# Two-layer GNN block: raw-engine kernel with in-tile edge deduplication and scatter-add, windowed one-hot node aggregation, and a lagged dense stage

A Trainium2 kernel in raw Bass, reviewed for correctness before it was run.

## The reference

~~~python
import numpy as np
import jax
import jax.numpy as jnp
def _softmax(x, axis=-1):
    return jax.nn.softmax(x, axis=axis)
def _gelu(x):
    return jax.nn.gelu(x, approximate=True)
def _silu(x):
    return jax.nn.silu(x)
def _sigmoid(x):
    return jax.nn.sigmoid(x)
def _layernorm(x, axis=-1, eps=1e-05):
    m = jnp.mean(x, axis=axis, keepdims=True)
    v = jnp.var(x, axis=axis, keepdims=True)
    return (x - m) / jnp.sqrt(v + eps)
def _scatter_add(tgt, idx, src, axis=0):
    return tgt.at[idx].add(src)
def _segment_sum(src, seg, n):
    return jax.ops.segment_sum(src, seg, n)
kernel_name = 'mk_gnn_resnorm_d2_gnn_r8_ea535e'
def setup_inputs(seed: int=0):
    np.random.seed(seed)
    _w = jnp.asarray
    def _rec_inputs():
        import jax
        import jax.numpy as jnp
        _gk = jax.random.key(seed)
        x = -0.0003713 + 1 * jax.random.normal(jax.random.fold_in(_gk, 1), (12500, 256), jnp.float32)
        _s = jax.random.randint(jax.random.fold_in(_gk, 2), (100000,), 0, 12500, jnp.int32)
        _d = jax.random.randint(jax.random.fold_in(_gk, 3), (100000,), 0, 12500, jnp.int32)
        _loop = jnp.arange(12500, dtype=jnp.int32)
        src = jnp.concatenate([_s, _d, _loop])
        dst = jnp.concatenate([_d, _s, _loop])
        _o = jnp.argsort(dst, stable=True)
        src = src[_o]
        dst = dst[_o]
        edge_attr_64 = 0.000189758 + 1.00013 * jax.random.normal(jax.random.fold_in(_gk, 12), (212500, 64), jnp.float32)
        return (x, src, dst, edge_attr_64)
    x, src, dst, edge_attr_64 = _rec_inputs()
    def _L0_gnn_setup():
        import jax, jax.numpy as jnp
        import numpy as np
        N_NODES = 6250
        key = jax.random.key(seed)
        k1, k2, k3 = jax.random.split(key, 3)
        x = jax.random.normal(k1, (N_NODES, 256), dtype=jnp.float32)
        W = jax.random.normal(k2, (256, 256), dtype=jnp.float32) * (1.0 / np.sqrt(256))
        edge_index = jax.random.randint(k3, (2, 200000), 0, N_NODES, dtype=jnp.int64)
        return {'x': x, 'W': W, 'edge_index': edge_index}
    _L0_gnn_all = _L0_gnn_setup()
    _L0_gnn_in = {k: v for k, v in _L0_gnn_all.items() if k in ('W',)}
    del _L0_gnn_all
    def _L1_gnn_setup():
        import jax, jax.numpy as jnp
        import numpy as np
        N_NODES = 6250
        N_EDGES = 100000
        NODE_IN = 256
        EDGE_OUT = 64
        GLOBAL_IN = 128
        NODE_OUT = 256
        HIDDEN = 512
        N_GRAPHS = 64
        key = jax.random.key(seed)
        ks = jax.random.split(key, 8)
        x = jax.random.normal(ks[0], (N_NODES, NODE_IN), dtype=jnp.float32)
        edge_index = jax.random.randint(ks[1], (2, N_EDGES), 0, N_NODES, dtype=jnp.int64)
        edge_attr = jax.random.normal(ks[2], (N_EDGES, EDGE_OUT), dtype=jnp.float32)
        u = jax.random.normal(ks[3], (N_GRAPHS, GLOBAL_IN), dtype=jnp.float32)
        batch = jnp.sort(jax.random.randint(ks[4], (N_NODES,), 0, N_GRAPHS, dtype=jnp.int64))
        in_dim = NODE_IN + EDGE_OUT + GLOBAL_IN
        b1s = 1.0 / np.sqrt(in_dim)
        b2s = 1.0 / np.sqrt(HIDDEN)
        W1 = jax.random.uniform(ks[5], (in_dim, HIDDEN), dtype=jnp.float32, minval=-b1s, maxval=b1s)
        b1 = jnp.zeros((HIDDEN,), dtype=jnp.float32)
        W2 = jax.random.uniform(ks[6], (HIDDEN, NODE_OUT), dtype=jnp.float32, minval=-b2s, maxval=b2s)
        b2 = jnp.zeros((NODE_OUT,), dtype=jnp.float32)
        return {'x': x, 'edge_index': edge_index, 'edge_attr': edge_attr, 'u': u, 'batch': batch, 'W1': W1, 'b1': b1, 'W2': W2, 'b2': b2}
    _L1_gnn_all = _L1_gnn_setup()
    _L1_gnn_in = {k: v for k, v in _L1_gnn_all.items() if k in ('u', 'W1', 'b1', 'W2', 'b2')}
    del _L1_gnn_all
    return {'x': x, 'src': src, 'dst': dst, 'edge_attr_64': edge_attr_64, 'L0_gnn_W': _L0_gnn_in['W'], 'L1_gnn_u': _L1_gnn_in['u'], 'L1_gnn_W1': _L1_gnn_in['W1'], 'L1_gnn_b1': _L1_gnn_in['b1'], 'L1_gnn_W2': _L1_gnn_in['W2'], 'L1_gnn_b2': _L1_gnn_in['b2']}
def reference(x, src, dst, edge_attr_64, L0_gnn_W, L1_gnn_u, L1_gnn_W1, L1_gnn_b1, L1_gnn_W2, L1_gnn_b2):
    import jax
    import jax.numpy as jnp
    def _L0_gnn_ref(x, W, edge_index):
        import jax, jax.numpy as jnp
        import numpy as np
        N_NODES = 6250
        N = x.shape[0]
        src, dst = (edge_index[0], edge_index[1])
        h = x @ W
        deg = jax.ops.segment_sum(jnp.ones_like(dst, dtype=h.dtype), dst, num_segments=N)
        deg_inv_sqrt = jnp.where(deg > 0, jax.lax.rsqrt(jnp.maximum(deg, 1)), 0.0)
        norm = deg_inv_sqrt[src] * deg_inv_sqrt[dst]
        msgs = h[src] * norm[:, None]
        out = jax.ops.segment_sum(msgs, dst, num_segments=N)
        return out
    def _L1_gnn_ref(x, edge_index, edge_attr, u, batch, W1, b1, W2, b2):
        import jax, jax.numpy as jnp
        import numpy as np
        N_NODES = 6250
        N_EDGES = 100000
        NODE_IN = 256
        EDGE_OUT = 64
        GLOBAL_IN = 128
        NODE_OUT = 256
        HIDDEN = 512
        N_GRAPHS = 64
        n = x.shape[0]
        src = edge_index[0]
        sums = jax.ops.segment_sum(edge_attr, src, num_segments=n)
        counts = jax.ops.segment_sum(jnp.ones((edge_attr.shape[0],), edge_attr.dtype), src, num_segments=n)
        edge_attr_agg = sums / jnp.maximum(counts, 1.0)[:, None]
        u_expanded = u[batch]
        combined = jnp.concatenate([x, edge_attr_agg, u_expanded], axis=1)
        h = jax.nn.relu(combined @ W1 + b1)
        return h @ W2 + b2
    edge_index = jnp.stack([src, dst])
    batch0 = jnp.zeros((12500,), jnp.int32)
    x = _layernorm(x + _L0_gnn_ref(x, L0_gnn_W, edge_index), axis=-1)
    x = _layernorm(x + _L1_gnn_ref(x, edge_index, edge_attr_64, L1_gnn_u, batch0, L1_gnn_W1, L1_gnn_b1, L1_gnn_W2, L1_gnn_b2), axis=-1)
    return x
_drawn_inputs = setup_inputs
def setup_inputs(seed=0):
    import zlib
    import numpy as np
    out = dict(_drawn_inputs(seed))
    spreads = {'L1_gnn_b1': (0.0, 0.1), 'L1_gnn_b2': (0.0, 0.1)}
    factors = {}
    for name, (base, spread) in spreads.items():
        noise = np.random.default_rng([zlib.crc32(name.encode()), seed]).standard_normal(out[name].shape)
        drawn = base * np.exp(spread * noise) if base else spread * noise
        out[name] = jnp.asarray(drawn.astype(out[name].dtype))
    for name, factor in factors.items():
        out[name] = (out[name] * factor).astype(out[name].dtype)
    return out
~~~

## The kernel

A first version; none has passed the check yet.

The edge pass merges equal sources inside each 128-edge tile with a matmul, scatter-adds the merged rows into four DRAM tables, and counts degrees with one-hot matmuls on the same stream. It also writes a degree-scaled copy of x. The node pass gathers scaled rows and adds them into a resident transposed accumulator through 64-wide windows, relying on sorted dst. The dense layers for a node tile run five iterations behind. A runtime flag selects a general path if the windows or the lag do not suit the data.

~~~python
import concourse.bass as bass
from concourse import mybir
from contextlib import ExitStack
F32 = mybir.dt.float32
BF16 = mybir.dt.bfloat16
I32 = mybir.dt.int32
ALU = mybir.AluOpType
ACT = mybir.ActivationFunctionType
AX = mybir.AxisListType
P = 128
G = 4
GE = P * G
TABLES = 4
WIN = 64
WIDE = 512
NT = 125
LAG = 5
EPS = 1e-5
def gnn_kernel(nc, x, src, dst, edge_attr, W, u, W1, b1, W2, b2, out):
    N, D = x.shape
    E, DE = edge_attr.shape
    H = W1.shape[1]
    DG = u.shape[1]
    KC = D // P
    HC = H // P
    FULL = E // GE
    TAIL = E - FULL * GE
    NG = FULL + 1
    ITER = NG // G
    TILES = N // NT
    HI = (N + P - 1) // P
    ROW = DE + 1
    SPAN = (N + WIDE - 1) // WIDE * WIDE
    WINDOWS = SPAN // WIDE
    EROWS = (N + P + P - 1) // P * P
    HALF = ITER // 2
    XS = 2
    assert NG % G == 0 and 0 < TAIL <= P and TILES * NT == N and ITER % 2 == 0
    assert D == KC * P and H == HC * P and DG == P and SPAN >= N + WIN
    assert HALF + TILES // XS <= ITER - 2 and TILES >= ITER - 1 - LAG
    etab = [nc.dram_tensor(f"edge_table{k}", (EROWS, ROW), F32, kind="Internal").ap() for k in range(TABLES)]
    xs_dram = nc.dram_tensor("x_scaled", (N, D), F32, kind="Internal").ap()
    dis_dram = nc.dram_tensor("dis", (HI * P,), F32, kind="Internal").ap()
    with ExitStack() as ctx:
        def sb(name, shape, dt=F32):
            return ctx.enter_context(nc.sbuf_tensor(name, shape, dt))
        def sem(name):
            return ctx.enter_context(nc.semaphore(name))
        aggT = sb("aggT", [P, KC, SPAN])
        src_all = sb("src_all", [P, NG, G], I32)
        dst_all = sb("dst_all", [P, NG, G], I32)
        rel = sb("rel", [P, NG, G])
        hi_all = sb("hi_all", [P, NG, G], I32)
        lo_all = sb("lo_all", [P, NG, G], I32)
        base_f = sb("base_f", [1, NG])
        base_i = sb("base_i", [1, NG], I32)
        due = sb("due", [P, NG])
        late = sb("late", [P, NG])
        worst = sb("worst", [P, 4])
        flag_f = sb("flag_f", [1, 1])
        flag = sb("flag", [1, 1], I32)
        ident = sb("ident", [P, P])
        lower = sb("lower", [P, P])
        iota_col = sb("iota_col", [P, P], BF16)
        iota_win = sb("iota_win", [P, WIDE])
        ones = sb("ones", [P, P])
        ones_b = sb("ones_b", [P, 1], BF16)
        junk = sb("junk", [P, 1])
        eps = sb("eps", [P, 1])
        srcs = sb("srcs", [P, 4, G])
        rows = sb("rows", [P, 4, G, D])
        oh_wide = sb("oh_wide", [P, G, WIDE])
        def share(whole, offset, shape, dt=F32):
            free = 1
            for k in shape[1:]:
                free *= k
            words = free * mybir.dt.size(dt) // 4
            view = whole[0:shape[0]].rearrange("p a b -> p (a b)")[:, offset:offset + words]
            if dt != F32:
                view = view.bitcast(dt)
            if len(shape) == 3:
                view = view.rearrange("p (a b) -> p a b", b=shape[2])
            if len(shape) == 4:
                view = view.rearrange("p (a b c) -> p a b c", b=shape[2], c=shape[3])
            return view, offset + words
        rows_2d = rows[:].rearrange("p s g d -> p (s g) d")
        attr, used = share(rows_2d, 0, [P, 4, G, DE])
        same, used = share(rows_2d, used, [P, 2, G, P])
        stage, used = share(rows_2d, used, [P, 4, G, ROW])
        xs_in, used = share(rows_2d, used, [NT, XS, D])
        earlier, used = share(oh_wide, 0, [P, 2, G, P], BF16)
        oh_hi, used = share(oh_wide, used, [P, 2, G, HI], BF16)
        oh_lo, used = share(oh_wide, used, [P, 2, G, P], BF16)
        xs_out, used = share(oh_wide, used, [NT, XS, D])
        rep = sb("rep", [P, 2, G])
        eidx = sb("eidx", [P, 4, G], I32)
        deg = sb("deg", [HI, P])
        dmask = sb("dmask", [HI, P])
        dsq = sb("dsq", [HI, P])
        dinv = sb("dinv", [HI, P])
        dis_h = sb("dis_h", [HI, P])
        dis_t = sb("dis_t", [TILES, NT])
        dis = sb("dis_nodes", [NT, TILES])
        gidx = sb("gidx", [P, 4, G], I32)
        oh = sb("oh", [P, 2, G, WIN])
        dst_f = sb("dst_f", [P, G])
        W_sb = sb("W_sb", [P, KC, D])
        W1_sb = sb("W1_sb", [P, KC, H])
        W1e_sb = sb("W1e_sb", [DE, H])
        W1u_sb = sb("W1u_sb", [DG, H])
        W2_sb = sb("W2_sb", [P, HC, D])
        b1_sb = sb("b1_sb", [P, HC])
        b2_sb = sb("b2_sb", [NT, D])
        u_sb = sb("u_sb", [DG, 1])
        hbias = sb("hbias", [P, HC])
        aggw = sb("aggw", [P, KC, NT])
        xt = sb("xt", [NT, D])
        et = sb("et", [NT, TABLES, ROW])
        esum = sb("esum", [NT, ROW])
        ecnt = sb("ecnt", [NT, 2])
        emean = sb("emean", [NT, DE])
        r = sb("r", [NT, D])
        y = sb("y", [NT, D])
        yb = sb("yb", [NT, D])
        z = sb("z", [NT, D])
        o_sb = sb("o_sb", [NT, D])
        carrier = sb("carrier", [1, 1])
        st1 = sb("st1", [NT, 6])
        mv1 = sb("mv1", [NT, 2])
        sd1 = sb("sd1", [NT, 2])
        st2 = sb("st2", [NT, 6])
        mv2 = sb("mv2", [NT, 2])
        sd2 = sb("sd2", [NT, 2])
        yT = sb("yT", [P, KC, NT])
        eT = sb("eT", [DE, NT])
        hT = sb("hT", [P, HC, NT])
        bank = [ctx.enter_context(nc.psum_tensor(f"bank{k}", [P, 512], F32)) for k in range(8)]
        src_ps = bank[0:2]
        sum_ps = bank[2:4]
        deg_ps = bank[4]
        agg_ps = bank[5:7]
        setup_ps = bank[7]
        l0_ps, tr_ps, h_ps, o_ps = bank[2], bank[3], bank[4], bank[7]
        REP = G * ROW
        src_head, src_rest, dst_in, weights_in = sem("src_head"), sem("src_rest"), sem("dst_in"), sem("weights_in")
        attr_in = [sem(f"attr_in{s}") for s in range(4)]
        xs_loaded, xs_stored, dis_stored, dis_loaded = sem("xs_loaded"), sem("xs_stored"), sem("dis_stored"), sem("dis_loaded")
        tables_zero, scattered = sem("tables_zero"), [sem(f"scattered{k}") for k in range(TABLES)]
        gathered = [sem(f"gathered{s}") for s in range(4)]
        x_loaded, e_loaded, out_stored = sem("x_loaded"), sem("e_loaded"), sem("out_stored")
        consts, pool_consts, zeroed, dst_padded = sem("consts"), sem("pool_consts"), sem("zeroed"), sem("dst_padded")
        split, based, base_bc, rel_done, check_step, worst_T, flag_ready = (
            sem("split"), sem("based"), sem("base_bc"), sem("rel_done"), sem("check_step"), sem("worst_T"), sem("flag_ready"))
        bias_mm, bias_done = sem("bias_mm"), sem("bias_done")
        src_copied, src_spread, same_done, earlier_done, summed, rep_done, idx_done, staged = (
            sem("src_copied"), sem("src_spread"), sem("same_done"), sem("earlier_done"), sem("summed"), sem("rep_done"),
            sem("idx_done"), sem("staged"))
        deg_oh, deg_mm = sem("deg_oh"), sem("deg_mm")
        deg_step, deg_root, dis_turned, dis_ready, xs_scaled = (
            sem("deg_step"), sem("deg_root"), sem("dis_turned"), sem("dis_ready"), sem("xs_scaled"))
        gidx_ready, oh_ready, agg_mm, agg_added = sem("gidx_ready"), sem("oh_ready"), sem("agg_mm"), sem("agg_added")
        wide_oh, wide_mm, wide_add, dst_copied, base_moved = (
            sem("wide_oh"), sem("wide_mm"), sem("wide_add"), sem("dst_copied"), sem("base_moved"))
        aggw_ready, l0_mm, r_done, stats1, var1, std1, rstd1, y_done, yb_done = (
            sem("aggw_ready"), sem("l0_mm"), sem("r_done"), sem("stats1"), sem("var1"), sem("std1"), sem("rstd1"),
            sem("y_done"), sem("yb_done"))
        esum_done, ecnt_done, ercp_done, emean_done = sem("esum_done"), sem("ecnt_done"), sem("ercp_done"), sem("emean_done")
        turned, turned_out, h_mm, h_relu, o_mm = sem("turned"), sem("turned_out"), sem("h_mm"), sem("h_relu"), sem("o_mm")
        z_done, stats2, var2, std2, rstd2, o_done = (
            sem("z_done"), sem("stats2"), sem("var2"), sem("std2"), sem("rstd2"), sem("o_done"))
        def at_least(eng, s, count):
            if not (isinstance(count, int) and count <= 0):
                eng.wait_ge(s, count)
        def passes(eng, last, body, first=0):
            body(first)
            if last > first + 1:
                with eng.Fori(first + 1, last) as i:
                    body(i)
        def shape_of(n):
            return (TAIL, 1) if isinstance(n, int) and n == FULL else (P, G)
        def edge_rows(a, n):
            if isinstance(n, int) and n == FULL:
                return a[FULL * GE:E, :].rearrange("(p g) f -> p g f", g=1)
            return a[bass.ds(n * GE, GE), :].rearrange("(p g) f -> p g f", g=G)
        def edge_pass(eng, step, start, count, drain):
            def iteration(i, kind):
                for s in range(G):
                    step(4 * i + s, i, s, kind)
            iteration(0, "deg")
            with eng.Fori(1, HALF - 1) as i:
                iteration(i, "deg")
            iteration(HALF - 1, "deg")
            start()
            with eng.Fori(HALF, HALF + TILES // XS) as i:
                iteration(i, "xs")
                count(i - HALF)
            for i in range(HALF + TILES // XS, ITER):
                iteration(i, "rest")
            drain()
        def nothing(*_):
            return None
        def node_pass(eng, step, dense, drain, ready=nothing):
            def iteration(i, t):
                for s in range(G):
                    step(4 * i + s, i, s)
                    if t is not None:
                        dense(t, s, 4 * i)
            iteration(0, None)
            with eng.Fori(1, LAG) as i:
                iteration(i, None)
            iteration(LAG, 0)
            with eng.Fori(LAG + 1, ITER - 1) as i:
                iteration(i, i - LAG)
            iteration(ITER - 1, ITER - 1 - LAG)
            drain()
            for t in range(ITER - LAG, TILES):
                for s in range(G):
                    dense(t, s, NG)
        def general_pass(eng, group, dense, finish=nothing):
            group(0)
            with eng.Fori(1, FULL) as n:
                group(n)
            group(FULL)
            finish()
            for s in range(G):
                dense(0, s, None)
            with eng.Fori(1, TILES - 1) as t:
                for s in range(G):
                    dense(t, s, None)
            for s in range(G):
                dense(TILES - 1, s, None)
        def by_flag(eng, fast, general):
            eng.wait_ge(flag_ready, 1)
            ok = eng.value_load(flag[0:1, 0:1], min_val=0, max_val=1)
            with eng.If(ok == 1):
                fast()
            with eng.Else():
                general()
        block = ctx.enter_context(nc.Block())
        @block.sync
        def _(sp):
            head = 16
            whole = src[0:FULL * GE].rearrange("(n p g) -> p n g", p=P, g=G)
            whole_d = dst[0:FULL * GE].rearrange("(n p g) -> p n g", p=P, g=G)
            with nc.allow_non_contiguous_dma(reason="small loads"):
                sp.dma_start(src_all[:, 0:head, :], whole[:, 0:head, :]).then_inc(src_head, 16)
                sp.wait_ge(dst_padded, 1)
                sp.dma_start(dst_all[:, 0:FULL, :], whole_d).then_inc(dst_in, 16)
                sp.dma_start(dst_all[0:TAIL, FULL, 0:1], dst[FULL * GE:E].rearrange("(p g) -> p g", g=1)).then_inc(dst_in, 16)
                sp.dma_start(src_all[:, head:FULL, :], whole[:, head:FULL, :]).then_inc(src_rest, 16)
                sp.dma_start(src_all[0:TAIL, FULL, 0:1], src[FULL * GE:E].rearrange("(p g) -> p g", g=1)).then_inc(src_rest, 16)
                sp.wait_ge(zeroed, 1)
                for k in range(TABLES):
                    sp.dma_start(etab[k].rearrange("(p r) f -> p (r f)", p=P),
                                 aggT[:].rearrange("p c n -> p (c n)")[:, 0:EROWS // P * ROW]).then_inc(tables_zero, 16)
                sp.dma_start(W_sb[:], W.rearrange("(c p) n -> p c n", p=P)).then_inc(weights_in, 16)
                sp.dma_start(W1_sb[:], W1[0:D, :].rearrange("(c p) n -> p c n", p=P)).then_inc(weights_in, 16)
                sp.dma_start(W1e_sb[:], W1[D:D + DE, :]).then_inc(weights_in, 16)
                sp.dma_start(W1u_sb[:], W1[D + DE:D + DE + DG, :]).then_inc(weights_in, 16)
                sp.dma_start(W2_sb[:], W2.rearrange("(c p) n -> p c n", p=P)).then_inc(weights_in, 16)
                sp.dma_start(b1_sb[:], b1.rearrange("(c p) -> p c", p=P)).then_inc(weights_in, 16)
                sp.dma_start(u_sb[:], u[0:1, :].rearrange("a d -> d a")).then_inc(weights_in, 16)
                sp.dma_start(b2_sb[:], b2.rearrange("(a d) -> a d", a=1).partition_broadcast(NT)).then_inc(weights_in, 16)
            def attr_load(n, i, s, kind):
                p, g = shape_of(n)
                at_least(sp, summed, n - 3)
                sp.dma_start(attr[0:p, s, 0:g, :], edge_rows(edge_attr, n)).then_inc(attr_in[s], 16)
            def dis_round_trip():
                sp.wait_ge(deg_step, 4)
                sp.dma_start(dis_dram.rearrange("(h l) -> h l", l=P), dis_h[:]).then_inc(dis_stored, 16)
                sp.wait_ge(dis_stored, 16)
                sp.dma_start(dis_t[:], dis_dram[0:N].rearrange("(t p) -> t p", p=NT)).then_inc(dis_loaded, 16)
            def xs_tiles(c):
                view = x[bass.ds(c * (XS * NT), XS * NT), :].rearrange("(k p) d -> p k d", p=NT)
                to = xs_dram[bass.ds(c * (XS * NT), XS * NT), :].rearrange("(k p) d -> p k d", p=NT)
                sp.dma_start(xs_in[:], view).then_inc(xs_loaded, 16)
                sp.wait_ge(xs_scaled, c + 1)
                sp.dma_start(to, xs_out[:]).then_inc(xs_stored, 16)
            edge_pass(sp, attr_load, dis_round_trip, xs_tiles, nothing)
            for k in range(TABLES):
                sp.wait_ge(scattered[k], 16 * (NG if k == 0 else FULL))
            def load_nodes(t):
                at_least(sp, r_done, t)
                sp.dma_start(xt[:], x[bass.ds(t * NT, NT), :]).then_inc(x_loaded, 16)
                at_least(sp, esum_done, t)
                for k in range(TABLES):
                    sp.dma_start(et[:, k, :], etab[k][bass.ds(t * NT, NT), :]).then_inc(e_loaded, 16)
            def store_nodes(t):
                sp.wait_ge(o_done, t + 1)
                sp.dma_start(out[bass.ds(t * NT, NT), :], o_sb[:]).then_inc(out_stored, 16)
            load_nodes(0)
            with sp.Fori(1, TILES) as t:
                load_nodes(t)
                store_nodes(t - 1)
            store_nodes(TILES - 1)
            sp.wait_ge(out_stored, 16 * TILES)
        @block.gpsimd
        def _(pool):
            nc.gpsimd.memset(ones[:], 1.0).then_inc(pool_consts, 1)
            nc.gpsimd.iota(iota_col[:], pattern=[[1, P]], base=0, channel_multiplier=0,
                           allow_small_or_imprecise_dtypes=True).then_inc(pool_consts, 1)
            nc.gpsimd.iota(iota_win[:], pattern=[[1, WIDE]], base=0, channel_multiplier=0,
                           allow_small_or_imprecise_dtypes=True).then_inc(pool_consts, 1)
            nc.gpsimd.iota(junk[:], pattern=[[1, 1]], base=N, channel_multiplier=1,
                           allow_small_or_imprecise_dtypes=True).then_inc(pool_consts, 1)
            nc.gpsimd.iota(due[:], pattern=[[NT, ITER], [0, G]], base=-NT * (LAG - 1), channel_multiplier=0,
                           allow_small_or_imprecise_dtypes=True).then_inc(pool_consts, 1)
            pool.wait_ge(pool_consts, 5)
            nc.gpsimd.affine_select(out=ident[:], in_=ones[:], compare_op=ALU.is_equal, fill=0.0, base=0,
                                    pattern=[[-1, P]], channel_multiplier=1).then_inc(pool_consts, 1)
            nc.gpsimd.affine_select(out=lower[:], in_=ones[:], compare_op=ALU.is_gt, fill=0.0, base=0,
                                    pattern=[[1, P]], channel_multiplier=-1).then_inc(pool_consts, 1)
            last_row, last_node = pool.to_reg(EROWS - 1), pool.to_reg(N - 1)
            def scatter(n, i, s, kind):
                p, tiles = shape_of(n)
                pool.wait_ge(staged, n + 1)
                pool.wait_ge(idx_done, n + 1)
                for g in range(tiles):
                    if g == 0:
                        at_least(pool, scattered[g], 16 * n)
                        pool.wait_ge(tables_zero, 16 * TABLES)
                    else:
                        pool.wait_ge(tables_zero, 16 * TABLES)
                        at_least(pool, scattered[g], 16 * n)
                    pool.indirect_dma_start(
                        etab[g][:, :], bass.IndirectOffsetOnAxis(eidx[0:p, s, g:g + 1], 0),
                        stage[0:p, s, g, :], None, bounds_check=last_row, oob_is_err=True,
                        compute_op=ALU.add).then_inc(scattered[g], 16)
            edge_pass(pool, scatter, nothing, nothing, nothing)
            pool.wait_ge(summed, NG)
            for k in range(TABLES):
                pool.wait_ge(scattered[k], 16 * (NG if k == 0 else FULL))
            def gather(n, s):
                p, tiles = shape_of(n)
                pool.wait_ge(xs_stored, 16 * (TILES // XS))
                pool.wait_ge(gidx_ready, n + 1)
                for g in range(tiles):
                    pool.indirect_dma_start(
                        rows[0:p, s, g, :], None, xs_dram[:, :],
                        bass.IndirectOffsetOnAxis(gidx[0:p, s, g:g + 1], 0),
                        bounds_check=last_node, oob_is_err=True).then_inc(gathered[s], 16)
            def fast_gather(n, i, s):
                at_least(pool, agg_mm, n - 3)
                gather(n, s)
            def general_gather(n):
                at_least(pool, wide_mm, n * WINDOWS)
                gather(n, 0)
            by_flag(pool,
                    lambda: node_pass(pool, fast_gather, nothing, nothing),
                    lambda: general_pass(pool, general_gather, nothing))
        @block.scalar
        def _(act):
            act.wait_ge(src_head, 16)
            act.wait_ge(consts, 2)
            def copy_src(n, s):
                p, g = shape_of(n)
                at_least(act, idx_done, n - 3)
                nc.scalar.copy(srcs[0:p, s, 0:g], src_all[0:p, n, 0:g]).then_inc(src_copied, 1)
            def evacuate(n, i, s):
                p, g = shape_of(n)
                act.wait_ge(summed, n + 1)
                for k in range(g):
                    at_least(act, scattered[k], 16 * (n - 3))
                nc.scalar.copy(stage[0:p, s, 0:g, :].rearrange("p g f -> p (g f)"),
                               sum_ps[s % 2][0:p, 0:g * ROW]).then_inc(staged, 1)
            def edge_step(n, i, s, kind):
                if not isinstance(n, int) or n + 2 < NG:
                    if isinstance(n, int) and n == 2:
                        act.wait_ge(src_rest, 32)
                    copy_src(n + 2, (s + 2) % 4)
                if not isinstance(n, int) or n > 0:
                    evacuate(n - 1, i, (s - 1) % 4)
                if kind == "xs" and s % 2 == 1:
                    scale_tile(i - HALF, s // 2)
            def scale_tile(c, k):
                if k == 0:
                    act.wait_ge(xs_loaded, 16 * (c + 1))
                    at_least(act, xs_stored, 16 * c)
                last = nc.scalar.activation(xs_out[:, k, :], xs_in[:, k, :], ACT.Copy,
                                            scale=dis[:, bass.ds(c * XS + k, 1)])
                if k == XS - 1:
                    last.then_inc(xs_scaled, 1)
            def roots():
                act.wait_ge(deg_step, 1)
                nc.scalar.activation(dsq[:], deg[:], ACT.Sqrt).then_inc(deg_root, 1)
                act.wait_ge(dis_ready, 1)
            copy_src(0, 0)
            copy_src(1, 1)
            edge_pass(act, edge_step, roots, nothing, lambda: evacuate(NG - 1, None, (NG - 1) % 4))
            def copy_idx(n, s, first=False):
                p, g = shape_of(n)
                nc.scalar.copy(gidx[0:p, s, 0:g], src_all[0:p, n, 0:g]).then_inc(gidx_ready, 1)
            def fast_step(n, i, s):
                m, sm = n + 2, (s + 2) % 4
                if isinstance(m, int) and m >= NG:
                    return
                im = i if s < 2 else i + 1
                at_least(act, gathered[sm], 16 * G * im)
                copy_idx(m, sm)
            def dense(t, s, adds):
                if s == 0:
                    if adds is not None:
                        at_least(act, agg_added, adds)
                    at_least(act, l0_mm, t)
                    nc.scalar.copy(aggw[:], aggT[:, :, bass.ds(t * NT, NT)]).then_inc(aggw_ready, 1)
                if s == 1:
                    act.wait_ge(var1, t + 1)
                    nc.scalar.activation(sd1[:, 0:1], mv1[:, 1:2], ACT.Sqrt, bias=eps[0:NT, :]).then_inc(std1, 1)
                if s == 2:
                    act.wait_ge(turned, t + 1)
                    nc.scalar.copy(yT[:].rearrange("p c n -> p (c n)"), tr_ps[:, 0:KC * NT]).then_inc(turned_out, 1)
                    nc.scalar.copy(eT[:], tr_ps[0:DE, KC * NT:(KC + 1) * NT]).then_inc(turned_out, 1)
                    act.wait_ge(h_mm, t + 1)
                    at_least(act, o_mm, t)
                    for j in range(HC):
                        last = nc.scalar.activation(hT[:, j, :], h_ps[:, j * NT:(j + 1) * NT], ACT.Relu,
                                                    bias=hbias[:, j:j + 1])
                    last.then_inc(h_relu, 1)
                if s == 3:
                    act.wait_ge(var2, t + 1)
                    nc.scalar.activation(sd2[:, 0:1], mv2[:, 1:2], ACT.Sqrt, bias=eps[0:NT, :]).then_inc(std2, 1)
            def general_group(n):
                at_least(act, wide_mm, n * WINDOWS)
                copy_idx(n, 0)
            def fast():
                copy_idx(0, 0)
                copy_idx(1, 1)
                node_pass(act, fast_step, dense, nothing)
            act.wait_ge(bias_done, 1)
            by_flag(act, fast, lambda: general_pass(act, general_group, dense,
                                                     lambda: act.wait_ge(wide_add, NG * WINDOWS)))
        @block.vector
        def _(dve):
            V = nc.vector
            V.memset(dst_all[:, FULL, :], -1).then_inc(dst_padded, 1)
            V.memset(aggT[:], 0.0).then_inc(zeroed, 1)
            V.memset(ones_b[:], 1.0).then_inc(consts, 1)
            V.memset(eps[:], EPS).then_inc(consts, 1)
            dve.wait_ge(dst_in, 32)
            dve.wait_ge(pool_consts, 7)
            V.tensor_scalar(hi_all[:], dst_all[:], 7, None, ALU.arith_shift_right).then_inc(split, 1)
            V.tensor_scalar(lo_all[:], dst_all[:], P - 1, None, ALU.bitwise_and).then_inc(split, 1)
            V.tensor_copy(base_f[:], dst_all[0:1, :, 0]).then_inc(based, 1)
            V.tensor_copy(base_i[:], dst_all[0:1, :, 0]).then_inc(based, 1)
            dve.wait_ge(base_bc, 1)
            V.tensor_tensor(rel[:], dst_all[:], setup_ps[:, 0:NG].unsqueeze(2).to_broadcast([P, NG, G]),
                            ALU.subtract).then_inc(rel_done, 1)
            V.tensor_tensor(late[:], due[:], setup_ps[:, 0:NG], ALU.subtract).then_inc(check_step, 1)
            q = oh_wide[:].rearrange("p g w -> p (g w)")[:, 0:NG * G].rearrange("p (n g) -> p n g", g=G)
            V.memset(q[:, FULL, :], -1.0).then_inc(check_step, 1)
            dve.wait_ge(rel_done, 1)
            dve.wait_ge(check_step, 2)
            V.scalar_tensor_tensor(q[:, 0:FULL, :], rel[:, 0:FULL, :], float(1 - WIN), rel[:, 0:FULL, :],
                                   ALU.add, ALU.mult).then_inc(check_step, 1)
            V.scalar_tensor_tensor(q[0:TAIL, FULL, 0:1], rel[0:TAIL, FULL, 0:1], float(1 - WIN),
                                   rel[0:TAIL, FULL, 0:1], ALU.add, ALU.mult).then_inc(check_step, 1)
            dve.wait_ge(check_step, 4)
            V.tensor_reduce(worst[:, 0:1], q, AX.XY, ALU.max).then_inc(check_step, 1)
            V.tensor_reduce(worst[:, 1:2], late[:], AX.X, ALU.max).then_inc(check_step, 1)
            dve.wait_ge(check_step, 6)
            V.tensor_tensor(worst[:, 2:3], worst[:, 0:1], worst[:, 1:2], ALU.max).then_inc(check_step, 1)
            dve.wait_ge(worst_T, 1)
            V.tensor_reduce(flag_f[:], setup_ps[0:1, 0:P], AX.X, ALU.max).then_inc(check_step, 1)
            dve.wait_ge(check_step, 8)
            V.tensor_scalar(flag[:], flag_f[:], 0.0, None, ALU.is_le).then_inc(flag_ready, 1)
            def compare(n, i, s):
                p, g = shape_of(n)
                dve.wait_ge(src_spread, n + 1)
                at_least(dve, summed, n - 1)
                b = s % 2
                V.tensor_tensor(same[0:p, b, 0:g, 0:p],
                                src_ps[b][0:p, :].rearrange("p (g e) -> p g e", g=G)[:, 0:g, 0:p],
                                srcs[0:p, s, 0:g].unsqueeze(2).to_broadcast([p, g, p]),
                                ALU.is_equal).then_inc(same_done, 1)
                dve.wait_ge(same_done, n + 1)
                V.tensor_tensor(earlier[0:p, b, 0:g, 0:p], same[0:p, b, 0:g, 0:p],
                                lower[0:p, 0:p].unsqueeze(1).to_broadcast([p, g, p]),
                                ALU.mult).then_inc(earlier_done, 1)
            def index(n, i, s):
                p, g = shape_of(n)
                dve.wait_ge(summed, n + 1)
                V.tensor_scalar(rep[0:p, s % 2, 0:g], sum_ps[s % 2][0:p, REP:REP + g], float(2 * EROWS),
                                junk[0:p, :], ALU.mult, ALU.min).then_inc(rep_done, 1)
                for k in range(g):
                    at_least(dve, scattered[k], 16 * (n - 3))
                dve.wait_ge(rep_done, n + 1)
                V.tensor_tensor(eidx[0:p, s, 0:g], rep[0:p, s % 2, 0:g], srcs[0:p, s, 0:g],
                                ALU.max).then_inc(idx_done, 1)
            def deg_one_hot(m, b):
                at_least(dve, deg_mm, m - 1)
                for g in range(G):
                    V.tensor_scalar(oh_hi[:, b, g, :], iota_col[:, 0:HI], hi_all[:, m, g:g + 1], None, ALU.is_equal)
                    last = V.tensor_scalar(oh_lo[:, b, g, :], iota_col[:], lo_all[:, m, g:g + 1], None, ALU.is_equal)
                last.then_inc(deg_oh, 1)
            def edge_step(n, i, s, kind):
                compare(n, i, s)
                if kind == "deg":
                    deg_one_hot(2 * n, 0)
                if not isinstance(n, int) or n > 0:
                    index(n - 1, i, (s - 1) % 4)
                if kind == "deg":
                    deg_one_hot(2 * n + 1, 1)
            def degree_factors():
                dve.wait_ge(deg_mm, NG)
                V.tensor_scalar(deg[:], deg_ps[0:HI, 0:P], 1.0, None, ALU.max).then_inc(deg_step, 1)
                V.tensor_scalar(dmask[:], deg_ps[0:HI, 0:P], 0.0, None, ALU.is_gt).then_inc(deg_step, 1)
                dve.wait_ge(deg_root, 1)
                V.reciprocal(dinv[:], dsq[:]).then_inc(deg_step, 1)
                dve.wait_ge(deg_step, 3)
                V.tensor_tensor(dis_h[:], dinv[:], dmask[:], ALU.mult).then_inc(deg_step, 1)
                dve.wait_ge(dis_turned, 1)
                V.tensor_copy(dis[:], setup_ps[0:NT, 256:256 + TILES]).then_inc(dis_ready, 1)
            dve.wait_ge(split, 2)
            edge_pass(dve, edge_step, degree_factors, nothing, lambda: index(NG - 1, None, (NG - 1) % 4))
            dve.wait_ge(bias_mm, 1)
            V.tensor_tensor(hbias[:], setup_ps[:, 400:400 + HC], b1_sb[:], ALU.add).then_inc(bias_done, 1)
            def one_hot(n, b):
                p, g = shape_of(n)
                at_least(dve, agg_mm, n - 1)
                V.tensor_tensor(oh[0:p, b, 0:g, :], rel[0:p, n, 0:g].unsqueeze(2).to_broadcast([p, g, WIN]),
                                iota_win[0:p, 0:WIN].unsqueeze(1).to_broadcast([p, g, WIN]),
                                ALU.is_equal).then_inc(oh_ready, 1)
            def add_window(n, b):
                base = dve.value_load(base_i[0:1, bass.ds(n, 1)], min_val=0, max_val=N - 1)
                dve.wait_ge(agg_mm, n + 1)
                at_least(dve, agg_added, n)
                to = aggT[:, :, bass.ds(base, WIN)]
                V.tensor_tensor(to, to, agg_ps[b][:, 0:KC * WIN].rearrange("p (c w) -> p c w", c=KC),
                                ALU.add).then_inc(agg_added, 1)
            def fast_step(n, i, s):
                one_hot(n, s % 2)
                if not isinstance(n, int) or n > 0:
                    add_window(n - 1, (s + 1) % 2)
            def dense(t, s, adds):
                if s == 0:
                    dve.wait_ge(e_loaded, 16 * TABLES * (t + 1))
                    V.tensor_reduce(esum[:], et[:].rearrange("p k f -> p f k"), AX.X, ALU.add).then_inc(esum_done, 1)
                    dve.wait_ge(esum_done, t + 1)
                    V.tensor_scalar(ecnt[:, 0:1], esum[:, DE:ROW], 1.0, None, ALU.max).then_inc(ecnt_done, 1)
                    dve.wait_ge(ecnt_done, t + 1)
                    V.reciprocal(ecnt[:, 1:2], ecnt[:, 0:1]).then_inc(ercp_done, 1)
                    dve.wait_ge(ercp_done, t + 1)
                    at_least(dve, turned, t)
                    V.tensor_scalar(emean[:], esum[:, 0:DE], ecnt[:, 1:2], None, ALU.mult).then_inc(emean_done, 1)
                if s == 1:
                    dve.wait_ge(l0_mm, t + 1)
                    dve.wait_ge(x_loaded, 16 * (t + 1))
                    V.scalar_tensor_tensor(r[:], l0_ps[0:NT, 0:D], dis[:, bass.ds(t, 1)], xt[:],
                                           ALU.mult, ALU.add).then_inc(r_done, 1)
                    dve.wait_ge(r_done, t + 1)
                    V.bn_stats(st1[:], r[:]).then_inc(stats1, 1)
                    dve.wait_ge(stats1, t + 1)
                    V.memset(carrier[:], 0.0)
                    V.bn_aggr(mv1[:], st1[:]).then_inc(var1, 1)
                    dve.wait_ge(std1, t + 1)
                    V.reciprocal(sd1[:, 1:2], sd1[:, 0:1]).then_inc(rstd1, 1)
                    dve.wait_ge(rstd1, t + 1)
                    V.tensor_scalar(y[:], r[:], mv1[:, 0:1], sd1[:, 1:2], ALU.subtract, ALU.mult).then_inc(y_done, 1)
                    dve.wait_ge(y_done, t + 1)
                    V.tensor_tensor(yb[:], y[:], b2_sb[:], ALU.add).then_inc(yb_done, 1)
                if s == 3:
                    dve.wait_ge(o_mm, t + 1)
                    dve.wait_ge(yb_done, t + 1)
                    V.tensor_tensor(z[:], o_ps[0:NT, 0:D], yb[:], ALU.add).then_inc(z_done, 1)
                    dve.wait_ge(z_done, t + 1)
                    V.bn_stats(st2[:], z[:]).then_inc(stats2, 1)
                    dve.wait_ge(stats2, t + 1)
                    V.memset(carrier[:], 0.0)
                    V.bn_aggr(mv2[:], st2[:]).then_inc(var2, 1)
                    dve.wait_ge(std2, t + 1)
                    V.reciprocal(sd2[:, 1:2], sd2[:, 0:1]).then_inc(rstd2, 1)
                    dve.wait_ge(rstd2, t + 1)
                    at_least(dve, out_stored, 16 * t)
                    V.tensor_scalar(o_sb[:], z[:], mv2[:, 0:1], sd2[:, 1:2], ALU.subtract, ALU.mult).then_inc(o_done, 1)
            def wide_window(n, w, k):
                p, g = shape_of(n)
                at_least(dve, wide_mm, k)
                at_least(dve, base_moved, k + n + 1)
                V.tensor_tensor(oh_wide[0:p, 0:g, :], dst_f[0:p, 0:g].unsqueeze(2).to_broadcast([p, g, WIDE]),
                                iota_win[0:p, :].unsqueeze(1).to_broadcast([p, g, WIDE]),
                                ALU.is_equal).then_inc(wide_oh, 1)
                dve.wait_ge(wide_oh, k + 1)
                V.tensor_scalar(dst_f[0:p, 0:g], dst_f[0:p, 0:g], float(-WIDE), None, ALU.add).then_inc(base_moved, 1)
                dve.wait_ge(wide_mm, k + 1)
                at_least(dve, wide_add, k)
                for c in range(KC):
                    to = aggT[:, c, bass.ds(w * WIDE, WIDE)]
                    last = V.tensor_tensor(to, to, agg_ps[c][:, :], ALU.add)
                last.then_inc(wide_add, 1)
            def general_group(n):
                p, g = shape_of(n)
                k0 = n * WINDOWS
                at_least(dve, base_moved, n * (WINDOWS + 1))
                V.tensor_copy(dst_f[0:p, 0:g], dst_all[0:p, n, 0:g]).then_inc(base_moved, 1)
                wide_window(n, 0, k0)
                with dve.Fori(1, WINDOWS) as w:
                    wide_window(n, w, k0 + w)
            by_flag(dve,
                    lambda: node_pass(dve, fast_step, dense, lambda: add_window(NG - 1, (NG - 1) % 2)),
                    lambda: general_pass(dve, general_group, dense))
        @block.tensor
        def _(pe):
            T = nc.tensor
            pe.wait_ge(pool_consts, 7)
            pe.wait_ge(consts, 2)
            pe.wait_ge(based, 1)
            T.matmul(setup_ps[:, 0:NG], ones[0:1, :], base_f[:], start=True, stop=True).then_inc(base_bc, 1)
            pe.wait_ge(check_step, 7)
            T.transpose(setup_ps[0:1, 0:P], worst[:, 2:3], ident[:]).then_inc(worst_T, 1)
            def spread(n, i, s):
                p, g = shape_of(n)
                pe.wait_ge(src_copied, n + 1)
                at_least(pe, same_done, n - 1)
                for k in range(g):
                    last = T.matmul(src_ps[s % 2][0:p, k * P:k * P + p], srcs[0:p, s, k:k + 1].to_broadcast([p, p]),
                                    ident[0:p, 0:p], start=True, stop=True)
                last.then_inc(src_spread, 1)
            def add_same(n, i, s):
                p, g = shape_of(n)
                b = s % 2
                pe.wait_ge(same_done, n + 1)
                pe.wait_ge(attr_in[s], 16 * (i + 1))
                at_least(pe, staged, n - 1)
                at_least(pe, idx_done, n - 1)
                for k in range(g):
                    T.matmul(sum_ps[b][0:p, k * ROW:k * ROW + DE], same[0:p, b, k, 0:p], attr[0:p, s, k, :],
                             start=True, stop=True)
                    T.matmul(sum_ps[b][0:p, k * ROW + DE:(k + 1) * ROW], same[0:p, b, k, 0:p], ones[0:p, 0:1],
                             start=True, stop=True)
                pe.wait_ge(earlier_done, n + 1)
                for k in range(g):
                    last = T.matmul(sum_ps[b][0:p, REP + k:REP + k + 1], earlier[0:p, b, k, 0:p], ones_b[0:p, :],
                                    start=True, stop=True)
                last.then_inc(summed, 1)
            def deg_count(m, b, first, final):
                pe.wait_ge(deg_oh, m + 1)
                for g in range(G):
                    last = T.matmul(deg_ps[0:HI, 0:P], oh_hi[:, b, g, :], oh_lo[:, b, g, :],
                                    start=first and g == 0, stop=final and g == G - 1)
                last.then_inc(deg_mm, 1)
            def edge_step(n, i, s, kind):
                spread(n, i, s)
                if not isinstance(n, int) or n > 0:
                    add_same(n - 1, i if s > 0 else i - 1, (s - 1) % 4)
                if kind == "deg":
                    deg_count(2 * n, 0, isinstance(n, int) and n == 0, False)
                    deg_count(2 * n + 1, 1, False, isinstance(n, int) and 2 * n + 1 == NG - 1)
            def turn_dis():
                pe.wait_ge(dis_loaded, 16)
                T.transpose(setup_ps[0:NT, 256:256 + TILES], dis_t[:], ident[0:TILES, 0:TILES]).then_inc(dis_turned, 1)
            edge_pass(pe, edge_step, turn_dis, nothing, lambda: add_same(NG - 1, ITER - 1, (NG - 1) % 4))
            pe.wait_ge(weights_in, 16 * 8)
            for j in range(HC):
                last = T.matmul(setup_ps[:, 400 + j:401 + j], W1u_sb[:, j * P:(j + 1) * P], u_sb[:], start=True, stop=True)
            last.then_inc(bias_mm, 1)
            pe.wait_ge(staged, NG)
            pe.wait_ge(idx_done, NG)
            pe.wait_ge(bias_done, 1)
            def sum_window(n, i, s):
                p, g = shape_of(n)
                b = s % 2
                pe.wait_ge(gathered[s], 16 * (G * i + g))
                pe.wait_ge(oh_ready, n + 1)
                at_least(pe, agg_added, n - 1)
                for c in range(KC):
                    for k in range(g):
                        last = T.matmul(agg_ps[b][:, c * WIN:(c + 1) * WIN], rows[0:p, s, k, c * P:(c + 1) * P],
                                        oh[0:p, b, k, :], start=k == 0, stop=k == g - 1)
                last.then_inc(agg_mm, 1)
            def dense(t, s, adds):
                if s == 0:
                    pe.wait_ge(aggw_ready, t + 1)
                    at_least(pe, r_done, t)
                    for c in range(KC):
                        last = T.matmul(l0_ps[0:NT, 0:D], aggw[:, c, :], W_sb[:, c, :], start=c == 0, stop=c == KC - 1)
                    last.then_inc(l0_mm, 1)
                if s == 1:
                    pe.wait_ge(y_done, t + 1)
                    pe.wait_ge(emean_done, t + 1)
                    at_least(pe, turned_out, 2 * t)
                    for c in range(KC):
                        T.transpose(tr_ps[:, c * NT:(c + 1) * NT], y[:, c * P:(c + 1) * P], ident[0:NT, 0:NT])
                    T.transpose(tr_ps[0:DE, KC * NT:(KC + 1) * NT], emean[:], ident[0:NT, 0:NT]).then_inc(turned, 1)
                if s == 2:
                    pe.wait_ge(turned_out, 2 * (t + 1))
                    at_least(pe, h_relu, t)
                    for j in range(HC):
                        for c in range(KC):
                            T.matmul(h_ps[:, j * NT:(j + 1) * NT], W1_sb[:, c, j * P:(j + 1) * P], yT[:, c, :],
                                     start=c == 0, stop=False)
                        last = T.matmul(h_ps[:, j * NT:(j + 1) * NT], W1e_sb[:, j * P:(j + 1) * P], eT[:],
                                        start=False, stop=True)
                    last.then_inc(h_mm, 1)
                if s == 3:
                    pe.wait_ge(h_relu, t + 1)
                    at_least(pe, z_done, t)
                    for j in range(HC):
                        last = T.matmul(o_ps[0:NT, 0:D], hT[:, j, :], W2_sb[:, j, :], start=j == 0, stop=j == HC - 1)
                    last.then_inc(o_mm, 1)
            def wide_window(n, k):
                p, g = shape_of(n)
                pe.wait_ge(wide_oh, k + 1)
                at_least(pe, wide_add, k)
                for c in range(KC):
                    for j in range(g):
                        last = T.matmul(agg_ps[c][:, :], rows[0:p, 0, j, c * P:(c + 1) * P], oh_wide[0:p, j, :],
                                        start=j == 0, stop=j == g - 1)
                last.then_inc(wide_mm, 1)
            def general_group(n):
                pe.wait_ge(gathered[0], 16 * G * (n + 1) if shape_of(n)[1] == G else 16 * (G * n + 1))
                wide_window(n, n * WINDOWS)
                with pe.Fori(1, WINDOWS) as w:
                    wide_window(n, n * WINDOWS + w)
            by_flag(pe,
                    lambda: node_pass(pe, sum_window, dense, nothing),
                    lambda: general_pass(pe, general_group, dense))
_INS = ['x', 'src', 'dst', 'edge_attr_64', 'L0_gnn_W', 'L1_gnn_u', 'L1_gnn_W1', 'L1_gnn_b1', 'L1_gnn_W2', 'L1_gnn_b2']
def kernel(**inputs):
    import numpy as _np
    import concourse.bacc as _bacc
    from concourse import mybir as _mybir
    from concourse.bass_utils import run_bass_kernel_spmd as _run
    nc = _bacc.Bacc("TRN2", target_bir_lowering=False, num_devices=1)
    arrays, args = {}, []
    for name in _INS:
        a = _np.ascontiguousarray(inputs[name])
        arrays[f"in_{name}_dram"] = a
        args.append(nc.dram_tensor(f"in_{name}_dram", a.shape, _mybir.dt.from_np(a.dtype), kind="ExternalInput").ap())
    out = nc.dram_tensor("out_0_dram", inputs['x'].shape, _mybir.dt.float32, kind="ExternalOutput").ap()
    gnn_kernel(nc, *args, out)
    r = _run(nc, [arrays], core_ids=[0])
    return r.results[0]["out_0_dram"]
~~~

## The check

The check is the build for the chip, then a run in the instruction-level simulator with its race detector on. The run must end, and the outputs must be finite and agree with the reference within bounds. The ways it can end:

A. it passes
B. a data race: two accesses to the same memory (SBUF, PSUM or DRAM) that nothing orders, a PSUM bank conflict among them
C. a semaphore race: a wait that different increments can meet, or an increment or clear that is not ordered with a wait and can change what the wait sees
D. deadlock or hang: instructions wait on each other for ever, whether the build finds the cycle, the simulator stops, or the run times out
E. NaN or inf turns up in an output or on the way
F. wrong values: finite, but they differ from the reference by more than the check allows
G. a read of memory that was never written or still holds another tile's data, or an access out of bounds
H. the build refuses the kernel: no space, an operand or instruction that the hardware rules do not allow, or a check of the builder such as low-precision accumulation
I. the chip stops the program with an error

## The review, before the run

The sizes are NG = 416 groups (FULL = 415, TAIL = 20), ITER = 104, TILES = 100, SPAN = 12800, EROWS = 12672.

**Space.** SBUF adds up to about 204,200 bytes per partition against roughly 212,990 usable. In `rows`, `attr`, `same`, `stage` and `xs_in` take 3600 of 4096 words. In `oh_wide`, the shared pieces take 1928 of 2048. All eight PSUM banks are used, and no matmul exceeds 512 columns.

**Shared buffers.** The gathers overwrite `attr`, `same`, `stage` and `xs_in`. Pool first waits for `summed` at NG, every `scattered[k]`, and `xs_stored` at 800, so each earlier reader has finished. `q` is consumed before `earlier` is written, because of `dve.wait_ge(check_step, 6)`. ACT writes `xs_out` only after `dis_ready`.

**Edge-pass slots.**
- `srcs` is rewritten after `idx_done >= n-3`, which covers its DVE and PE readers.
- `same` and `earlier` wait for `summed >= n-1`.
- `src_ps` waits for `same_done >= n-1`.
- `sum_ps` waits for both `staged` and `idx_done` at n-1.
- `eidx` and `stage` wait for `scattered[k] >= 16*(n-3)`.

**DMA semaphores.** Scatters into one table are chained, so one is in flight per semaphore. `attr_in[s]` has one load in flight. The four gathers on `gathered[s]`, and the four loads per tile on `e_loaded`, are only waited on as complete sets. The tail gather gives 16*(4*103+1), which matches PE's wait.

**Progress.** At `HALF` the chain DVE, ACT, DVE, SP, PE, DVE for `dis` closes, because every engine has finished group 207 or needs nothing later. In the xs loop SP stops on `xs_scaled`. ACT reaches step 4i+3 using only attribute groups up to 4i+2, which are already issued. In the node pass `copy_idx` runs two groups ahead, so the gather, window sum and dense waits have no cycle.

**Scatter and indices.** A duplicate source goes to row N+p, unique per partition and at most 12627, below 12672. No index repeats in one DMA. All table rows are zeroed, with 128*6435 = 12672*65. The final window ends at or below 12563, inside 12800.

**Lagged read of aggT.** ACT copies tile t = i-5 once `agg_added >= 4i`, while DVE keeps adding. The flag demands base[4i] >= 125*(i-4) = 125*(t+1), so later windows are disjoint from the tile. With 17 edges per node, base[412] is near 12408 against 12375. That leaves about 33 nodes, with a fluctuation of a few nodes there. A group spans about 30 nodes against 64. The fast path should be taken. This is clean if the detector compares real addresses.

**Dense stage.** `y` and `emean` are protected by `turned >= t`, `tr_ps` by `turned_out`, `hT` by `o_mm`, and `o_sb` by `out_stored`. Same-engine read-after-write pairs carry waits. `b2_sb` reaches DVE through PE's `weights_in` wait and then `bias_mm`. Accumulation groups within a bank run one after another, so a new start does not cut an open sum.

**Initialisation and numerics.** Padding dst is -1, so its high one-hot is all zero. Tail accesses use 20 partitions and one column. One-hots and counts are exact in bf16, and the remaining arithmetic is fp32. The W1 row split, `hbias`, and variance plus eps match the reference.

**Least trusted place.** `evacuate` (ACT) and `index` (DVE) both read `sum_ps[s % 2]`, released by the same `summed` count with no order between them. Both are reads, at columns 0:260 and 260:264, so no data is at stake. The Trainium skill's PSUM page says that two reads from different engines in one bank and quadrant collide on silicon. If the detector counts read against read, this fails at once. An ordinary race rule needs a write, and every write to that bank is ordered.

Builder risks are small: the `due` iota with two pattern dims on a flat tile, the int32 pointer scalars in `deg_one_hot` (the skill's VectorE page allows them), and `partition_broadcast` of a [1, D] view.

Chances: A 56%, B 18%, C 4%, D 5%, E 1%, F 4%, G 3%, H 8%, I 1%.

Forecast: A

## The result

The version failed with a data race.

~~~text
PsumBankConflict: PSUM bank conflict (core 0): Activation READ(bank2) and the earlier DVE READ(bank2) both use PSUM bank 2, partitions 0-31, and nothing orders them: the earlier instruction is DVE instruction #47 and engine Activation is only synchronized with DVE instructions through #36. Two engines may not access one 2048-byte PSUM bank within the same 32-partition quadrant at the same time, reads included and whether or not their bytes overlap (here partitions 0-127 on DVE and 0-127 on Activation): the bank is one single-ported RAM per partition and the hardware does not arbitrate. On trn2 the NEFF runs to completion and NRT reports TRAINIUM_NC_ERROR_TYPE_PSUM_COLLISION (NRT_EXEC_COMPLETED_WITH_ERR, code 1004), a colliding read can return corrupted data and a colliding Activation or DVE write is mostly dropped; measured for every pairing of a PE write, an Activation read or write and a DVE read or write in one block, clean across quadrants and across banks. Order the two with a semaphore wait, or put them on different banks. (neuron-cc's scheduler fences such pairs, in a pass concourse does not run; Tile serializes the accesses to each PSUM bank.)
Prior Instruction I-1571 : DVE TensorScalarPtr wait:S[summed]>=1 out=[dt.float32@rep_set:[[8, 128], [1, 4]]] in=[dt.float32@bank2_set+260:[[512, 128], [1, 4]], 25344, dt.float32@junk_set:[[1, 128], [1, 1]]] op0=AluOpType.mult reverse0=False op1=AluOpType.min reverse1=False apply_transpose=False is_tensor_scalar_addr=False is_scalar_tensor_tensor=False is_tensor_tensor_scan=False negate_second_output=False  update:S[rep_done]++1
Current Instruction I-897 : ACT TensorCopy wait:S[summed]>=1 out=[dt.float32@rows_set+2048:[[4096, 128], [1, 260]]] in=[dt.float32@bank2_set:[[512, 128], [1, 260]]]  update:S[staged]++1
~~~

## The repair

A later version passed the same check. Against the failing version:

~~~diff
--- before.py
+++ after.py
@@ -141,7 +141,7 @@
         agg_ps = bank[5:7]
         setup_ps = bank[7]
         l0_ps, tr_ps, h_ps, o_ps = bank[2], bank[3], bank[4], bank[7]
-        REP = G * ROW
+        rep_ps = agg_ps
         src_head, src_rest, dst_in, weights_in = sem("src_head"), sem("src_rest"), sem("dst_in"), sem("weights_in")
         attr_in = [sem(f"attr_in{s}") for s in range(4)]
         xs_loaded, xs_stored, dis_stored, dis_loaded = sem("xs_loaded"), sem("xs_stored"), sem("dis_stored"), sem("dis_loaded")
@@ -313,15 +313,14 @@
             last_row, last_node = pool.to_reg(EROWS - 1), pool.to_reg(N - 1)
             def scatter(n, i, s, kind):
                 p, tiles = shape_of(n)
-                pool.wait_ge(staged, n + 1)
-                pool.wait_ge(idx_done, n + 1)
+                landed = pool.to_reg(16 * n) if not isinstance(n, int) else 16 * n
+                filled = n + 1 if isinstance(n, int) else pool.to_reg(n + 1)
+                pool.wait_ge(tables_zero, 16 * TABLES)
+                pool.wait_ge(staged, filled)
+                pool.wait_ge(idx_done, filled)
                 for g in range(tiles):
-                    if g == 0:
-                        at_least(pool, scattered[g], 16 * n)
-                        pool.wait_ge(tables_zero, 16 * TABLES)
-                    else:
-                        pool.wait_ge(tables_zero, 16 * TABLES)
-                        at_least(pool, scattered[g], 16 * n)
+                    pool.wait_ge(tables_zero, 16 * TABLES)
+                    at_least(pool, scattered[g], landed)
                     pool.indirect_dma_start(
                         etab[g][:, :], bass.IndirectOffsetOnAxis(eidx[0:p, s, g:g + 1], 0),
                         stage[0:p, s, g, :], None, bounds_check=last_row, oob_is_err=True,
@@ -332,8 +331,9 @@
                 pool.wait_ge(scattered[k], 16 * (NG if k == 0 else FULL))
             def gather(n, s):
                 p, tiles = shape_of(n)
+                copied = pool.to_reg(n + 1) if not isinstance(n, int) else n + 1
                 pool.wait_ge(xs_stored, 16 * (TILES // XS))
-                pool.wait_ge(gidx_ready, n + 1)
+                pool.wait_ge(gidx_ready, copied)
                 for g in range(tiles):
                     pool.indirect_dma_start(
                         rows[0:p, s, g, :], None, xs_dram[:, :],
@@ -479,7 +479,7 @@
             def index(n, i, s):
                 p, g = shape_of(n)
                 dve.wait_ge(summed, n + 1)
-                V.tensor_scalar(rep[0:p, s % 2, 0:g], sum_ps[s % 2][0:p, REP:REP + g], float(2 * EROWS),
+                V.tensor_scalar(rep[0:p, s % 2, 0:g], rep_ps[s % 2][0:p, 0:g], float(2 * EROWS),
                                 junk[0:p, :], ALU.mult, ALU.min).then_inc(rep_done, 1)
                 for k in range(g):
                     at_least(dve, scattered[k], 16 * (n - 3))
@@ -629,7 +629,7 @@
                              start=True, stop=True)
                 pe.wait_ge(earlier_done, n + 1)
                 for k in range(g):
-                    last = T.matmul(sum_ps[b][0:p, REP + k:REP + k + 1], earlier[0:p, b, k, 0:p], ones_b[0:p, :],
+                    last = T.matmul(rep_ps[b][0:p, k:k + 1], earlier[0:p, b, k, 0:p], ones_b[0:p, :],
                                     start=True, stop=True)
                 last.then_inc(summed, 1)
             def deg_count(m, b, first, final):
~~~

## Which parts matter

Each of these was run through the same check:

- only the part of the repair at lines 316 to 324 (from `pool.wait_ge(staged, n + 1)`) of the failing version: failed with a data race, as before
- only the part of the repair at lines 335 to 336 (from `pool.wait_ge(xs_stored, 16 * (TILES // XS))`) of the failing version: failed with a data race, as before
- the repair without its part at lines 316 to 324 (from `pool.wait_ge(staged, n + 1)`) of the failing version: passed the check
- the repair without its part at lines 335 to 336 (from `pool.wait_ge(xs_stored, 16 * (TILES // XS))`) of the failing version: passed the check

## Why

**The fault.** `add_same` puts two results into one PSUM bank. The merged rows and counts go to columns 0 to 259 of `sum_ps[b]`. The duplicate counts go to `sum_ps[b][0:p, REP + k:REP + k + 1]`, where `REP = G * ROW` is 4 * 65 = 260. The last matmul increments `summed`.

That one increment releases both readers of the bank:
- ACT, in `evacuate`, runs `act.wait_ge(summed, n + 1)` and copies `sum_ps[s % 2][0:p, 0:g * ROW]`.
- DVE, in `index`, runs `dve.wait_ge(summed, n + 1)` and reads `sum_ps[s % 2][0:p, REP:REP + g]`.

Neither waits for the other. The bytes are disjoint, but bank and partitions are the same. The tool counts reads against reads within a bank and quadrant.

**How the message comes about.** Both instructions wait on `S[summed]>=1`, so this is group 0 in `bank2`. ACT reads 260 columns and DVE reads 4 columns at `+260`.

The DVE numbers can be counted:
- 18 instructions run before the edge pass.
- Step 0 adds two in `compare` and eight in each of two `deg_one_hot` calls, which reaches 36.
- Step 1 adds two in `compare` and eight in `deg_one_hot(2 * n, 0)`, which reaches 46.
- `index(0)` issues its `tensor_scalar` as #47.

PE, before it raises `summed` to 1, has passed `deg_count(1, ...)` with `pe.wait_ge(deg_oh, m + 1)`, that is `deg_oh` at 2, set by #36. So `summed` carries ACT's knowledge of DVE as far as #36 and no further.

The gap recurs in every group. Before `evacuate(n-1)`, ACT's `copy_src(n+2)` waits for `idx_done` at n-1, which covers groups only up to n-2.

**What removes it.** Three changes act together: `rep_ps = agg_ps`, the matmul output `rep_ps[b][0:p, k:k + 1]`, and the operand `rep_ps[s % 2][0:p, 0:g]` in `index`. DVE now reads banks 5 and 6 while ACT reads banks 2 and 3. The pair no longer shares a RAM, so this is a cure and not a silenced check.

The borrowed banks are safe:
- The edge pass does not otherwise use `agg_ps`.
- `at_least(pe, idx_done, n - 1)` guards each bank's reuse two groups later.
- `pe.wait_ge(idx_done, NG)` stands before the first aggregation matmul.
- `summed` still fires on the last matmul of the group. Matmuls complete in order, so it still covers the `sum_ps` writes.

**What has nothing to do with it.** The Pool changes in `scatter` and `gather` move waits or hold counts in registers. Each alone still failed with the data race, and the repair passed with either one alone left out.

**What is not settled.** The three bank changes without both Pool parts were not run, though Pool touches no PSUM here. Keeping one bank and ordering the two reads with a semaphore, which the tool offers, was not run.

## On a chip

It can do harm on a chip when the two reads overlap in time. The Trainium skill's PSUM page reports that a ScalarE read and a VectorE read of one bank and quadrant raise `PSUM_COLLISION`, end the run with status 1004 and mostly return wrong data, even at disjoint columns. Here that could spoil `stage` or `rep`, and so the scattered sums or their row indices; how often these two reads would overlap in this kernel was not run.

## The review in hindsight

The review found the exact place. It named `evacuate` and `index`, saw that one `summed` count releases both "with no order between them", gave the columns, and wrote "If the detector counts read against read, this fails at once." It still forecast A and gave B 18%.

The step that went wrong is "An ordinary race rule needs a write"; the rest of that sentence, that every write to the bank is ordered, holds. The step assumes that the check reports a PSUM conflict only where there is a write. The check's data-race outcome expressly includes a PSUM bank conflict, and the review had just stated that two reads collide in one bank and quadrant.

In "Both are reads, at columns 0:260 and 260:264, so no data is at stake" the conclusion is also wrong, because colliding reads mostly return wrong data.

The code settled the rest before any run. `REP = G * ROW` puts both results in one 512-column bank. ACT's latest wait on `idx_done` before `evacuate(n-1)` lags at least one group behind. With no ordering wait in the code, this suspicion was open and should have decided the forecast.

## What to carry to other kernels

For each PSUM bank, list every engine that reads or writes it and require an ordering between each pair on the same 32-partition quadrant, reads against reads included. Disjoint columns do not help. When one matmul group's semaphore releases both ACT and DVE onto one bank and quadrant, either give each its own bank, as the passing repair does, or order one behind the other. A borrowed bank also needs its earlier and later users fenced, as `idx_done` does here for the later ones.
